# A change to a kernel

A Trainium2 kernel in raw Bass. Each change is traced through the code before it is run; then its result is given, and at the end why.

## The inputs

From the reference program:

~~~python
kernel_name = 'mk_recurrent_d1_jaxref_r8_23be85'
~~~

The reference program's inputs, by name, type and shape:

~~~text
L0_attn_hidden_states: float32 [2, 1024, 512]
L0_attn_w_qkv: float32 [1536, 512]
L0_attn_q_ln_w: float32 [512]
L0_attn_q_ln_b: float32 [512]
L0_attn_k_ln_w: float32 [512]
L0_attn_k_ln_b: float32 [512]
L0_attn_w_out: float32 [512, 512]
L0_ffn_lora_A: float32 [8, 16, 512]
L0_ffn_lora_B: float32 [8, 512, 16]
L0_ffn_W: float32 [512, 512]
L0_ffn_bias: float32 [512]
L0_ffn_lora_weights: float32 [8]
~~~

## The kernel

This version passes the check below. Parts that the changes do not touch are left out, as marked.

~~~python
from contextlib import ExitStack
import concourse.bass as bass
from concourse import mybir
F32 = mybir.dt.float32
F32R = mybir.dt.float32r
BF16 = mybir.dt.bfloat16
ALU = mybir.AluOpType
ACT = mybir.ActivationFunctionType
AX = mybir.AxisListType
P = 128
B, S, D = 2, 1024, 512
H = 32
HD = D // H
DC = D // P
TILES = B * S // P
GT = 4
GROUPS = TILES // GT
SB = S // P
CLIP = 8.0
LN_EPS = 1e-5
NR, LR = 8, 16
LORA_SCALE = 32 / LR
QH = 4
QUADS = B * H // QH
BUFS = 3
PARTS = 3
N_ALIBI = 4 * PARTS
HALF = 64
TERMS = [(0, 0), (0, 1), (1, 0)]
R_DOT = N_ALIBI
R_MAX = R_DOT + len(TERMS) * HD
K_MAX = R_MAX
R_LOW = R_MAX + 2
K_EXP = R_LOW + 1
CW = 512
MASKED = -1e30
TB = 4
assert K_EXP <= HALF
UNITS = [(1, kb) for kb in (0, 7, 1, 6, 2, 5, 3, 4)] + [(0, kb) for kb in (0, 3, 1, 2)]
NU, NU1 = 12, 8
NPROB = 4
LAG = 2
def unit_cols(u):
    c, kb = UNITS[u]
    q0 = max(CW * c, P * kb)
    return q0, CW * (c + 1) - q0
def is_diag(u):
    c, kb = UNITS[u]
    return kb >= 4 * c
def unit_pairs(u):
    return 2 if unit_cols(u)[1] > CW // 2 else 1
DIAG1 = sum(is_diag(u) for u in range(NU1))
DIAG = sum(is_diag(u) for u in range(NU))
def diag_before(u):
    return sum(is_diag(x) for x in range(u))
MAX = [[(0, 0, 0), (0, 4, 1), (1, 0, 0), (1, 4, 1)], [(0, 1, 0), (1, 1, 0)],
# ... lines 57 to 60 left out
def piece_cols(qb, kc):
    return min(CW, P * (qb + 1) - CW * kc)
HEAD = 4
TURN_R, NRED = 18, NMAX + 1
FIRST, LAST = QUADS, 0
def slot_at(r):
    i = HEAD + r - (r > TURN_R)
    return 1 + i // NMAX, i % NMAX
def slot_of_end(end):
    return next(r for r in range(NRED) if r != TURN_R and slot_at(r)[1] == end)
def has_slot(left, r):
    return r == TURN_R or slot_at(r)[0] <= left or left == LAST and r in WO_SLOTS
def has_unit(left, u):
    return left < FIRST if u < NU1 else left >= 1
def spread():
    out, done, cols = [], 0, [unit_cols(u)[1] for u in range(NU)]
    for u in range(NU):
        at = [sum(cols[:u]) + cols[u] * (j + 1) / 2 for j in range(2)]
        for a in at:
            upto = round(NRED * a / sum(cols))
            out.append(range(done, upto))
            done = upto
    return out
SPREAD = spread()
assert SPREAD[-1].stop == NRED
def after_slot(r):
    return min(NU - 1, next((u for u in range(1, NU) if SPREAD[2 * u - 1].stop > r), NU - 1))
ROWS_U = [after_slot(slot_of_end(end) + 2) for end in (END0, END1)]
ROWS_Q = [slot_at(slot_of_end(end))[0] for end in (END0, END1)]
assert ROWS_U[0] != ROWS_U[1]
HEAD_ROWS = int(HEAD > END0)
U_TAKE1 = NU1 - 1 + LAG
U_TAKE0 = LAG - 1
WO_SLOTS = (0, 1)
RING = 7
# ... lines 96 to 115 left out
EXP_AT, ROWS_AT, RED_AT, OWNER, FULL_E = places()
PLACES = -(-len(OWNER) // RING) * RING
FULL_X = FULL_E - 2
def has_rows(left, c):
    return ROWS_Q[c] <= left
def has_place(left, at):
    if at not in OWNER:
        return False
    kind, number = OWNER[at]
    if kind == "red":
        return has_slot(left, number // 2)
    if at in ROWS_AT.values():
        return has_rows(left, 0 if ROWS_AT[0] == at else 1)
    return has_unit(left, max(u for (u, j), first in EXP_AT.items() if first <= at))
def count(left, kind, at=PLACES):
    return sum(OWNER[x][0] == kind for x in range(at) if has_place(left, x))
def exp_base(n, left):
    if left == FIRST:
        return HEAD_ROWS
    if left == LAST:
        return HEAD_ROWS + count(FIRST, "exp") + (QUADS - 2) * FULL_E + count(1, "exp") + FULL_E - count(2, "exp")
    return n * FULL_E + HEAD_ROWS + count(FIRST, "exp")
def red_base(n, left):
    if left == FIRST:
        return HEAD
    if left == LAST:
        return HEAD + (QUADS - 1) * NRED + count(1, "red") // 2
    return (n + 1) * NRED + HEAD
def unit_base(n, left):
    if left == FIRST:
        return 0
    return n * (FULL_X // 2) + sum(unit_pairs(u) for u in range(NU1, NU))
def pairs_before(left, u):
    return sum(unit_pairs(x) for x in range(u) if has_unit(left, x))
assert count(BUFS, "exp") == FULL_E == count(2, "exp") and count(2, "red") == 2 * NRED
assert all(has_place(FIRST, at) for at in range(PLACES - 2 * RING, PLACES) if at in OWNER)
def build(nc, x_in, w_qkv, q_w, q_b, k_w, k_b, w_out, lora_a, lora_b, ffn_w, ffn_bias, lora_w, alibi, out):
    with ExitStack() as ctx:
        sem = lambda name: ctx.enter_context(nc.semaphore(name))
        sb = lambda name, shape, dt: ctx.enter_context(nc.sbuf_tensor(name, shape, dt))
        scratch = {(t, part): nc.dram_tensor(f"{t}{part + 1}_scratch", [B, D, S], F32R, kind="Internal").ap()
                   for t in "qk" for part in range(2)}
        alibi_r = nc.dram_tensor("alibi_scratch", [2, H, N_ALIBI, S], F32R, kind="Internal").ap()
        psum = ctx.enter_context(nc.psum_tensor("psum", [P, 8, 512], F32))
        bank = [psum[:, i, :] for i in range(8)]
        v_all = sb("v_all", [P, QUADS, SB, QH * HD], F32)
        z_all = sb("z_all", [P, TILES, D], F32)
        ident = sb("ident", [P, P], F32)
        mask_q = [sb(f"mask_q{i}", [P, 2 * P], BF16) for i in range(2)]
# ... lines 165 to 169 left out
        turner = Turner(nc, sem, sb, [bank[6], bank[7]], ident, scratch)
        quad_in = QuadLoads(sem, scratch, alibi, alibi_r, ones, low)
        project_stage(nc, sem, bank, turner, quad_in, v_all, z_all, ident, mask_q, mask_k, qT0, kT0, ones,
                      x_in, w_qkv, q_w, q_b, k_w, k_b, lora_a, lora_b, ffn_w, ffn_bias, lora_w)
        attn = v_all
# ... lines 175 to 177 left out
        def stage(pool, n, i, t):
            pool.tensor_copy(at[t % 2].rearrange("p (m f) -> p m f", f=QH * HD),
                             av[:, bass.ds((i >> 1) % B, 1), :, bass.ds((i % 2) * TB + t, 1), :]
                             .rearrange("p a m k f -> p (a m k) f")).then_inc(staged, 1)
        qT = [qT0] + [sb(f"qT{i}", [P, 2, S], F32R) for i in range(1, BUFS)]
        kT = [kT0] + [sb(f"kT{i}", [P, 2, S], F32R) for i in range(1, BUFS)]
        assert (QUADS - 1) % BUFS == 0
        wo_hi = kT[1][:, :, :].rearrange("p a (b d) -> p (a b) d", d=D)
        wo_lo = qT[1][:, :, :].rearrange("p a (b d) -> p (a b) d", d=D)
        attend_stage(nc, sem, bank, turner, quad_in, qT, kT, v_all, ident, mask_q, mask_k, attn, w_out, wo_hi, wo_lo, stage)
        combine_stage(nc, sem, bank, x_in, wo_hi, wo_lo, z_all, at, staged, stage, ident, out)
class Turner:
    UP = 4
    FULL0, LO0, STORE0 = 4, 2, 32
    def __init__(self, nc, sem, sb, qk_bank, ident, scratch):
        self.nc, self.qk_bank, self.ident, self.scratch = nc, qk_bank, ident, scratch
        self.qk = [sb(f"qk{i}", [P, 2, 2, D], F32) for i in range(2)]
        self.full = [sb(f"full{i}", [P, 2, 2 * P], F32) for i in range(2)]
        self.part = [[sb(f"part{x + 1}_{i}", [P, 2, 2 * P], F32R) for i in range(2)] for x in range(2)]
        self.ln = sb("ln", [P, 4, DC], F32)
        self.qk_norm = sem("qk_norm")
        self.qk_turned = sem("qk_turned")
        self.qk_full = sem("qk_full")
        self.qk_hi = sem("qk_hi")
        self.qk_lo = sem("qk_lo")
        self.qk_store = [sem(f"qk_stored{i}") for i in range(2)]
    def tensor(self, pe, n, par, k, pair):
        pe.wait_ge(self.qk_norm, (n >> 2) * 2 + 2)
        pe.wait_ge(self.qk_full, 2 * n - 2 + self.FULL0)
        for x in range(2):
            c = 2 * (k % 2) + x
            for t in range(2):
                mm = pe.transpose(self.qk_bank[par][:, (2 * x + t) * P:(2 * x + t + 1) * P],
                                  self.qk[pair][:, k // 2, t, c * P:(c + 1) * P], self.ident[:, :])
        mm.then_inc(self.qk_turned, 1)
    def scalar(self, act, n, par, k, pair):
        i = k // 2
        act.wait_ge(self.qk_turned, n + 1)
        act.wait_ge(self.qk_lo, n - 1 + self.LO0)
        act.wait_ge(self.qk_store[par], (n >> 1) * 32 + self.STORE0)
        for x in range(2):
            c = 2 * (k % 2) + x
            act.activation(self.full[par][:, x, :], self.qk_bank[par][:, x * 2 * P:(x + 1) * 2 * P], ACT.Identity,
                           bias=self.ln[:, 2 * i + 1, c:c + 1], scale=self.ln[:, 2 * i, c:c + 1]).then_inc(self.qk_full, 1)
        act.wait_ge(self.qk_full, 2 * n + 2 + self.FULL0)
        act.activation(self.part[0][par][:, :, :], self.full[par][:, :, :], ACT.Copy).then_inc(self.qk_hi, 1)
    def gpsimd(self, pool, n, par, k, pair):
        pool.wait_ge(self.qk_hi, n + 1)
        pool.tensor_tensor(self.part[1][par][:, :, :], self.full[par][:, :, :], self.part[0][par][:, :, :].bitcast(F32),
                           ALU.subtract).then_inc(self.qk_lo, 1)
    def sync(self, sp, n, par, k, pair):
        t, c0 = "qk"[k // 2], 2 * (k % 2)
        row, tok = (n >> 4) % B, (n >> 2) % 4
        for x, (ready, start) in enumerate(((self.qk_hi, 0), (self.qk_lo, self.LO0))):
            sp.wait_ge(ready, n + 1 + start)
            dst = self.scratch[t, x][bass.ds(row, 1), c0 * P:(c0 + 2) * P, bass.ds(tok * 2 * P, 2 * P)].bitcast(F32)
            sp.dma_start(dst.rearrange("a (c p) t -> p (a c) t", p=P), self.part[x][par][:, :, :].bitcast(F32))\
              .then_inc(self.qk_store[par], 16)
    def last_pair(self, k):
        return (TILES // 2 - 1) * self.UP + k, k % 2, k, 1
    def stored(self, sp, tiles):
        for par in range(2):
            sp.wait_ge(self.qk_store[par], tiles * 32 + self.STORE0)
class QuadLoads:
    SEM = 16 * 2 * 2 * (len(TERMS) + 1)
    def __init__(self, sem, scratch, alibi, alibi_r, ones, low):
        self.scratch, self.alibi, self.alibi_r, self.ones, self.low = scratch, alibi.bitcast(BF16), alibi_r, ones, low
        self.loaded = [sem(f"qk_loaded{i}") for i in range(BUFS)]
        self.ones_in = sem("ones_in")
        self.ones_set = sem("ones_set")
        self.alibi_in = sem("alibi_in")
    def convert_alibi(self, pool):
        pool.dma_start(self.alibi_r.rearrange("t h r s -> (t h r) s"), self.alibi.rearrange("t h r s -> (t h r) s"))\
            .then_inc(self.alibi_in, 16)
    def load(self, sp, n, s, q, k):
        for tile, t in ((k, 1), (q, 0)):
            for g in range(2):
                r0 = HALF * g
                rows = self.alibi_r[t].bitcast(F32).rearrange("(m p g) r s -> g m r p s", p=2, g=2)[g]
                sp.dma_start(tile[r0:r0 + N_ALIBI, :, :].bitcast(F32), rows[bass.ds(n % (H // QH), 1)]
                             .rearrange("a r p s -> (a r) p s")).then_inc(self.loaded[s], 16)
                for j, term in enumerate(TERMS):
                    src = self.scratch["qk"[t], term[t]].bitcast(F32).rearrange("b (m p g d) s -> g (b m) d p s", p=2, g=2, d=HD)[g]
                    r1 = r0 + R_DOT + HD * j
                    sp.dma_start(tile[r1:r1 + HD, :, :].bitcast(F32), src[bass.ds(n, 1)].rearrange("a d p s -> (a d) p s"))\
                      .then_inc(self.loaded[s], 16)
    def low_rows(self, pool):
        for t in range(2):
            for b in range(SB):
                value = -2.0 ** (6 + 112 - 32 * b) if t == 0 else 2.0 ** (32 * b - 112)
                pool.memset(self.low[t][:, b * P + t * HALF:b * P + (t + 1) * HALF], value).then_inc(self.ones_set, 1)
                pool.memset(self.low[t][:, b * P + (1 - t) * HALF:b * P + (2 - t) * HALF], 0.0).then_inc(self.ones_set, 1)
    ROWS_SET = 1 + 4 * SB
    ROWS_IN = 16 * 2 * 3
    def load_rows(self, sp, q, k):
        for g in range(2):
            r0 = HALF * g + R_MAX
            sp.dma_start(k[r0:r0 + 2, :, :].bitcast(F32).rearrange("r p (a t) -> r (p a) t", t=P),
                         self.ones[:, :].unsqueeze(1).broadcast_to([2, 2 * SB, P])).then_inc(self.ones_in, 16)
            for tile, t in ((q, 0), (k, 1)):
                r1 = HALF * g + R_LOW
                sp.dma_start(tile[r1:r1 + 1, :, :].bitcast(F32), self.low[t][:, :].unsqueeze(1).broadcast_to([1, 2, S]))\
                    .then_inc(self.ones_in, 16)
def project_stage(nc, sem, bank, turner, quad_in, v_all, z_all, ident, mask_q, mask_k, qT0, kT0, ones,
                  x_in, w_qkv, q_w, q_b, k_w, k_b, lora_a, lora_b, ffn_w, ffn_bias, lora_w):
    WG = 4
    with ExitStack() as ctx:
        sb = lambda name, shape, dt: ctx.enter_context(nc.sbuf_tensor(name, shape, dt))
        wt_hi = sb("wt_hi", [P, DC, WG * D], F32R)
        wt_lo = sb("wt_lo", [P, DC, WG * D], F32R)
        w_raw = [z_all[:, 2 * GT:3 * GT, :], z_all[:, 3 * GT:4 * GT, :]]
        w_raw += [turner.qk[i][:, :, :, :].rearrange("p a b d -> p (a b) d") for i in range(2)]
        xt = sb("xt", [P, GT, D], F32)
        xT_hi = [sb(f"xT_hi{i}", [P, DC, P], F32R) for i in range(2)]
        xT_lo = [sb(f"xT_lo{i}", [P, DC, P], F32R) for i in range(2)]
        ln_rows = sb("ln_rows", [4 * DC, P], F32)
        qk, qk_norm = turner.qk, turner.qk_norm
        bias_bc = sb("bias_bc", [P, D], F32)
        la, lbt = z_all[:, GT, :], z_all[:, GT + 1, :]
        lb = z_all[:, GT + 2, :].rearrange("p (t r) -> p t r", t=DC)
        lwb = sb("lwb", [P, NR], F32)
        eps = sb("eps", [P, 1], F32)
        st = sb("st", [P, 3, 6], F32)
        mv = sb("mv", [P, 3, 2], F32)
        sd = sb("sd", [P, 3], F32)
        rs = sb("rs", [P, 3], F32)
        consts = sem("consts")
        x_in_sem = [sem(f"x_loaded{i}") for i in range(GT)]
        w_in_sem = [sem(f"w_loaded{i}") for i in range(WG)]
        lora_in = sem("lora_loaded")
        small_in = sem("small_loaded")
# ... lines 309 to 338 left out
        UP = turner.UP
        LORA, SMALL = 16 * (1 + DC + 1), 16 * 5
        PREP = len(prep_bank)
        vt = v_all[:, :, :, :].rearrange("p (b m) k f -> p b m k f", b=B)
        def groups(eng, body):
            body(0, True, False)
            with eng.Fori(1, GROUPS - 1) as g:
                body(g, False, False)
            body(GROUPS - 1, False, True)
        def units(g, t, first, unit):
            if not (first and t < 2):
                for x in range(2):
                    k = 2 * (t % 2) + x
                    unit((g * 2 + t // 2 - 1) * UP + k, k % 2, k, 1 - t // 2)
        with nc.Block() as block:
            @block.sync
            def _(sp):
                def load_w(g):
                    sp.dma_start(w_raw[g], w_src[g].rearrange("(t p) d -> p t d", p=P)).then_inc(w_in_sem[g], 16)
                def load_x(t):
                    sp.dma_start(xt[:, t, :], xr[t]).then_inc(x_in_sem[t], 16)
# ... lines 360 to 375 left out
                def body(g, first, last):
                    for t in range(GT):
                        if not last:
                            sp.wait_ge(x_turned, g * GT + t + 1)
                            sp.dma_start(xt[:, t, :], xr[bass.ds(g * GT + GT + t, 1)].rearrange("a p d -> (a p) d")).then_inc(x_in_sem[t], 16)
                        units(g, t, first, lambda *unit: turner.sync(sp, *unit))
                        if last and t == 1:
                            turner.stored(sp, SB)
                            sp.wait_ge(quad_in.alibi_in, 16)
                            quad_in.load(sp, 0, 0, qT0, kT0)
                            sp.wait_ge(quad_in.ones_set, quad_in.ROWS_SET)
                            quad_in.load_rows(sp, qT0, kT0)
                groups(sp, body)
            @block.gpsimd
            def _(pool):
# ... lines 391 to 396 left out
                def put(m, row, at, fill):
                    pool.affine_select(out=m, in_=m, compare_op=ALU.not_equal, fill=fill, base=-at,
                                       pattern=[[1, m.shape[1]]], channel_multiplier=-row).then_inc(consts, 1)
# ... lines 400 to 408 left out
                quad_in.convert_alibi(pool)
                pool.memset(ones[:, :], 1.0).then_inc(quad_in.ones_set, 1)
                quad_in.low_rows(pool)
                pool.sem_inc(turner.qk_lo, turner.LO0)
                for i in range(2):
                    pool.sem_inc(turner.qk_store[i], turner.STORE0)
                def body(g, first, last):
                    for t in range(GT):
                        units(g, t, first, lambda *unit: turner.gpsimd(pool, *unit))
# ... lines 418 to 421 left out
                def weights_hi(g):
                    for n in range(g * DC, (g + 1) * DC):
                        act.wait_ge(w_turned, n + 1)
                        act.activation(wt_hi[:, n % DC, g * D:(g + 1) * D], prep_bank[n % PREP][:, :], ACT.Copy).then_inc(w_hi_done, 1)
                def x_deviation(n):
                    act.wait_ge(x_stat, n + 1)
                    act.activation(sd[:, 2:3], mv[:, 2, 1:2], ACT.Sqrt, bias=eps[:, 0:1]).then_inc(x_sd, 1)
                def x_split(n, par):
                    act.wait_ge(x_turned, n + 1)
                    act.activation(xT_hi[par][:, :, :], turn_bank[par][:, :].rearrange("p (c t) -> p c t", c=DC),
                                   ACT.Copy).then_inc(x_hi, 1)
# ... lines 433 to 441 left out
                def body(g, first, last):
                    for t in range(GT):
                        n = g * GT + t
                        nxt = not (last and t == GT - 1)
                        if nxt:
                            x_deviation(n + 1)
                        units(g, t, first, lambda *unit: turner.scalar(act, *unit))
                        act.wait_ge(qk_stat, n + 1)
                        act.activation(sd[:, 0:2], mv[:, 0:2, 1], ACT.Sqrt, bias=eps[:, 0:1]).then_inc(qk_sd, 1)
                        if nxt:
                            x_split(n + 1, (t + 1) % 2)
# ... lines 453 to 473 left out
                def turn_x(n, t):
                    pe.wait_ge(x_norm, n + 1)
                    for c in range(DC):
                        mm = pe.transpose(turn_bank[t % 2][:, c * P:(c + 1) * P], xt[:, t, c * P:(c + 1) * P], ident[:, :])
                    mm.then_inc(x_turned, 1)
                def project(n, t, which, signal):
                    wcols = slice(which * D, (which + 1) * D)
                    terms = [(xT_hi, wt_hi), (xT_hi, wt_lo), (xT_lo, wt_hi)]
                    for j, (a, w) in enumerate(terms):
                        for c in range(DC):
                            mm = pe.matmul(out_bank[which], a[t % 2][:, c, :], w[:, c, wcols],
                                           start=(j == 0 and c == 0), stop=(j == 2 and c == DC - 1))
                    mm.then_inc(signal, 1)
# ... lines 487 to 524 left out
            def _(v):
# ... lines 526 to 528 left out
                CHAIN = 5
                chained = [0]
                def chain(ins, base):
                    chained[0] += 1
                    ins.then_inc(dve, 1)
                    v.wait_ge(dve, base + chained[0])
                def stats(slot, src, base):
                    chain(v.bn_stats(st[:, slot, :], src), base)
                    v.sem_inc(waited, 1)
                    return v.bn_aggr(mv[:, slot, :], st[:, slot, :])
                def x_stats(t, k, base):
                    v.wait_ge(x_in_sem[t], 16 * k)
                    stats(2, xt[:, t, :], base).then_inc(x_stat, 1)
                def x_normalise(n, t, base):
                    v.wait_ge(x_sd, n + 1)
                    chain(v.reciprocal(rs[:, 2:3], sd[:, 2:3]), base)
                    v.tensor_scalar(xt[:, t, :], xt[:, t, :], mv[:, 2, 0:1], rs[:, 2:3], ALU.subtract, ALU.mult).then_inc(x_norm, 1)
                def x_split(n, par):
                    v.wait_ge(x_hi, n + 1)
                    v.tensor_tensor(xT_lo[par][:, :, :], turn_bank[par][:, :].rearrange("p (c t) -> p c t", c=DC),
                                    xT_hi[par][:, :, :].bitcast(F32), ALU.subtract).then_inc(x_lo, 1)
                def weights_lo(g):
                    for n in range(g * DC, (g + 1) * DC):
                        v.wait_ge(w_hi_done, n + 1)
                        v.tensor_tensor(wt_lo[:, n % DC, g * D:(g + 1) * D], prep_bank[n % PREP][:, :],
                                        wt_hi[:, n % DC, g * D:(g + 1) * D].bitcast(F32), ALU.subtract).then_inc(w_lo_done, 1)
# ... lines 555 to 563 left out
                v.wait_ge(lb_turned, 1)
                v.tensor_scalar(lbt[:, :], turn_bank[1][:, :], LORA_SCALE, None, ALU.mult).then_inc(lbt_ready, 1)
                weights_lo(2)
                x_split(0, 0)
                weights_lo(3)
                v.wait_ge(ln_turned, 1)
                for i, scale in enumerate((HD ** -0.5, 1.0)):
                    ins = v.tensor_scalar(turner.ln[:, 2 * i:2 * i + 2, :],
                                          turn_bank[1][:, 2 * i * DC:2 * (i + 1) * DC].rearrange("p (a c) -> p a c", c=DC),
                                          scale, None, ALU.mult)
                ins.then_inc(ln_scaled, 1)
                v.wait_ge(small_in, SMALL)
                before = chained[0]
                def body(g, first, last):
                    for t in range(GT):
                        n = g * GT + t
                        nxt = not (last and t == GT - 1)
                        base = n * CHAIN + before
                        pair = qk[t // 2]
# ... lines 583 to 595 left out
                        half = g >> 1
                        dst = vt[:, bass.ds(half, 1), :, bass.ds((g % 2) * GT + t, 1), :].rearrange("p a m k f -> p (a m k) f")
                        v.tensor_scalar(dst, out_bank[2].rearrange("p (m f) -> p m f", f=QH * HD), -CLIP, CLIP,
                                        ALU.max, ALU.min).then_inc(v_done, 1)
                        if nxt:
# ... lines 601 to 607 left out
                        v.wait_ge(z_out, n + 1)
                        v.tensor_tensor(z_all[:, bass.ds(n, 1), :].rearrange("p a d -> p (a d)"), out_bank[3], bias_bc[:, :],
                                        ALU.add).then_inc(z_done, 1)
                groups(v, body)
def attend_stage(nc, sem, bank, turner, quad_in, qT, kT, v_all, ident, mask_q, mask_k, attn, w_out, wo_hi, wo_lo, stage):
    with ExitStack() as ctx:
        sb = lambda name, shape, dt: ctx.enter_context(nc.sbuf_tensor(name, shape, dt))
        vq = [sb(f"vq{i}", [P, SB, QH, 32], F32) for i in range(BUFS)]
        prob = [sb(f"prob{i}", [P, QH, CW], F32) for i in range(NPROB)]
        oT = [sb(f"oT{i}", [P, CW], F32) for i in range(2)]
        top = sb("top", [P, 2, 2, SB + 4], F32)
        mcol = [sb(f"mcol{i}", [P, 2, 2, 2, 4], F32R) for i in range(2)]
        mrow = [sb(f"mrow{i}", [32, P], F32) for i in range(2)]
        inv = sb("inv", [P, 2 * 4, QH], F32)
        warm = sb("warm", [P, 1], F32)
        wo_raw = turner.qk[0][:, :, :, :].rearrange("p a b d -> p (a b) d")
        ring, out_t = bank[0:RING], bank[RING]
        loaded, LOADS = quad_in.loaded, quad_in.SEM
        v_filled = sem("v_filled")
        v_copied = sem("v_copied")
        red_out = [sem(f"red_out{g}") for g in range(2)]
        red_done = sem("red_done")
        m_chain = sem("m_chain")
        m_cols = [sem(f"m_cols{c}") for c in range(2)]
        m_in = [sem(f"m_in{c}") for c in range(2)]
        rows_out = sem("rows_out")
        exp_out = [sem(f"exp_out{g}") for g in range(2)]
        exp_done = sem("exp_done")
        unit_seen = sem("unit_seen")
        masked = sem("masked")
        pv_done = sem("pv_done")
        o_taken = sem("o_taken")
        inv_done = sem("inv_done")
        wo_in = sem("wo_loaded")
        wo_hi_done = sem("wo_hi_done")
        ROWS_SEM = 16 * 4
        ROWS0, PV0 = 64, 16
        turn_after = {0: 0, 1: 1, 2: 2, 3: 3}
        HRING = RING - 1
        def steps(eng, step):
            step(-1, BUFS - 1, -1, FIRST)
            with eng.Fori(0, QUADS // BUFS - 1) as i:
                for s in range(BUFS):
                    step(i * BUFS + s, s, i, BUFS)
            for n in range(QUADS - QUADS % BUFS - BUFS, QUADS):
                step(n, n % BUFS, n // BUFS, QUADS - 1 - n)
        def unit_number(n, left, u):
            return u - NU1 if left == FIRST else n * NU + (NU - NU1) + u
        def masked_number(n, left, u):
            return diag_before(u) - DIAG1 if left == FIRST else n * DIAG + (DIAG - DIAG1) + diag_before(u)
        def exp_number(n, left, at):
            return exp_base(n, left) + count(left, "exp", at)
        with nc.Block() as block:
            @block.sync
            def _(sp):
                def send_rows(s, c):
                    for g in range(2):
                        for p in range(2):
                            r = HALF * g + R_MAX
                            j = 16 * g + 8 * p
                            sp.dma_start(qT[s][r:r + 2, p, c * CW:(c + 1) * CW].bitcast(F32).rearrange("x (b t) -> x b t", t=P),
                                         mrow[c][j:j + 8, :]).then_inc(m_in[c], 16)
                for k in range(2):
                    turner.sync(sp, *turner.last_pair(k))
                for s in range(1, BUFS):
                    quad_in.load_rows(sp, qT[s], kT[s])
                quad_in.load(sp, 1, 1, qT[1], kT[1])
                for k in range(2, turner.UP):
                    turner.sync(sp, *turner.last_pair(k))
                if HEAD_ROWS:
                    sp.wait_ge(exp_done, 1)
                    send_rows(0, 0)
                quad_in.load(sp, 2, 2, qT[2], kT[2])
                turner.stored(sp, TILES)
                sp.dma_start(wo_raw[:, :, :], w_out.rearrange("(t p) d -> p t d", p=P)).then_inc(wo_in, 16)
                def step(n, s, i, left):
                    for c in sorted(range(2), key=lambda c: ROWS_U[c]):
                        if has_rows(left, c):
                            sp.wait_ge(exp_done, exp_number(n, left, ROWS_AT[c]) + 1)
                            send_rows((s + ROWS_Q[c]) % BUFS, c)
                    if BUFS <= left < FIRST:
                        sp.wait_ge(exp_done, exp_number(n, left, EXP_AT[NU1 - 1, unit_pairs(NU1 - 1) - 1]) + 2)
                        quad_in.load(sp, n + BUFS, s, qT[s], kT[s])
                steps(sp, step)
                sp.wait_ge(m_in[0], ROWS_SEM * QUADS + ROWS0)
                sp.wait_ge(m_in[1], ROWS_SEM * QUADS + ROWS0)
            @block.gpsimd
            def _(pool):
                for c in range(2):
                    pool.sem_inc(m_in[c], ROWS0)
                for k in range(2):
                    turner.gpsimd(pool, *turner.last_pair(k))
                for i in range(BUFS):
                    pool.memset(vq[i][:, :, :, :], 1.0).then_inc(v_filled, 1)
                pool.wait_ge(v_filled, BUFS)
                def copy_v(n, s):
                    pool.tensor_copy(vq[s][:, :, :, 0:HD], v_all[:, bass.ds(n, 1), :, :]
                                     .rearrange("p a k (h d) -> p (a k) h d", h=QH)).then_inc(v_copied, 1)
                for k in range(2, turner.UP):
                    turner.gpsimd(pool, *turner.last_pair(k))
                def step(n, s, i, left):
                    if left >= 1:
                        if left < FIRST:
                            pool.wait_ge(pv_done, unit_number(n - 2, 0, NU1) + PV0)
                        copy_v(n + 1, (s + 1) % BUFS)
                    for u in range(NU):
                        if has_unit(left, u) and is_diag(u):
                            pool.wait_ge(exp_done, exp_number(n, left, EXP_AT[u, unit_pairs(u) - 1]) + 2)
                            pool.sem_inc(unit_seen, 1)
                            pool.affine_select(out=prob[u % NPROB][:, :, 0:P], in_=prob[u % NPROB][:, :, 0:P], compare_op=ALU.is_ge,
                                               fill=0.0, base=0, pattern=[[0, QH], [1, P]], channel_multiplier=-1).then_inc(masked, 1)
                    if left == LAST:
                        pool.wait_ge(red_done, 2 * red_base(n, left) + count(left, "red"))
                        stage(pool, 0, 0, 0)
                steps(pool, step)
            @block.scalar
            def _(act):
                def copy_rows(c, number, src):
                    act.wait_ge(rows_out, number + 1)
                    act.activation(mrow[c][:, :], src[0:32, 0:P], ACT.Copy).then_inc(exp_done, 1)
                for k in range(turner.UP):
                    turner.scalar(act, *turner.last_pair(k))
                act.activation(warm[:, :], ident[:, 0:1], ACT.Exp)
                if HEAD_ROWS:
                    copy_rows(0, 0, ring[2 * HEAD % HRING])
                def take_output(n, left, u, c):
                    act.wait_ge(pv_done, unit_number(n, left, u) + 1 + PV0)
                    act.activation(oT[c][:, :], out_t[:, :], ACT.Copy).then_inc(o_taken, 1)
                def take_weights(n, left, slots):
                    for r in slots:
                        for x in range(2):
                            if left == LAST and r in WO_SLOTS:
                                act.wait_ge(red_out[x], red_base(n, left) + r + 1)
                                act.activation(wo_hi[:, 2 * r + x, :], ring[(RED_AT[r] + x) % RING], ACT.Copy).then_inc(wo_hi_done, 1)
                def step(n, s, i, left):
                    for u in range(NU):
                        for c in range(2):
                            if u == ROWS_U[c] and has_rows(left, c):
                                act.wait_ge(m_in[c], (n + ROWS_Q[c]) * ROWS_SEM + ROWS0)
                                copy_rows(c, 2 * n + 2 + HEAD_ROWS + (ROWS_U[c] > ROWS_U[1 - c]), ring[ROWS_AT[c] % RING])
                        if has_unit(left, u):
                            w, np = unit_cols(u)[1], unit_pairs(u)
                            act.wait_ge(pv_done, unit_number(n, left, u) - NPROB + 1 + PV0)
                            for j in range(np):
                                if j == 1:
                                    take_weights(n, left, SPREAD[2 * u])
                                for g in range(2):
                                    src = ring[(EXP_AT[u, j] + g) % RING]
                                    act.wait_ge(exp_out[g], unit_base(n, left) + pairs_before(left, u) + j + 1)
                                    if np == 2:
                                        act.activation(prob[u % NPROB][:, 2 * j + g, 0:w], src[:, 0:w], ACT.Exp).then_inc(exp_done, 1)
                                    else:
                                        act.activation(prob[u % NPROB][:, g:QH:2, 0:w], src[:, 0:2 * w].rearrange("r (p w) -> r p w", p=2),
                                                       ACT.Exp).then_inc(exp_done, 1)
                            take_weights(n, left, SPREAD[2 * u + 1] if np == 2 else [*SPREAD[2 * u], *SPREAD[2 * u + 1]])
                        if u == U_TAKE0 and left < FIRST:
                            take_output(n, left, -1, 0)
                        if u == U_TAKE1 and left < FIRST:
                            take_output(n, left, NU1 - 1, 1)
                steps(act, step)
            @block.tensor
            def _(pe):
                pe.sem_inc(pv_done, PV0)
                def bank_free(n, left, at):
                    back, of = at - RING, left
                    while True:
                        if back < 0:
                            if of == FIRST:
                                break
                            back, of = back + PLACES, of if of == BUFS else of + 1
# ... lines 778 to 781 left out
                    before = n if of == left and back < at else n - 1
                    if of == FIRST and back < 0:
                        uses = [x for x in range(2 * HEAD + HEAD_ROWS) if x % HRING == at % RING]
                        if at % RING < HRING and uses:
# ... lines 786 to 796 left out
                def maxima_slot(s, pieces, banks, free):
                    qb, kc = pieces[0][1:]
                    w, n, diag = piece_cols(qb, kc), len(pieces), kc == qb // 4
                    def mask(j, g, dst, cols, start, stop):
                        rows = slice(HALF * g, HALF * (g + 1))
                        src = mask_k[j][rows, g, 2 * P - cols:2 * P]
                        if len(dst.shape) == 3:
                            src = src.unsqueeze(1).broadcast_to([HALF, n, cols])
                        return pe.matmul(dst, mask_q[j][rows, P * g:P * (g + 1)], src, start=start, stop=stop)
                    several = diag and n > 1
                    if several:
                        for j in range(2):
                            for g in range(2):
                                if j == 0:
                                    free(g)
                                mask(j, g, banks[g][:, 0:n * w].rearrange("r (n w) -> r n w", n=n), w, j == 0, False)
                    for x, (p, qb, kc) in enumerate(pieces):
                        for g in range(2):
# ... lines 815 to 840 left out
                def apply_v(n, s, left, u):
# ... lines 842 to 853 left out
                    mm.then_inc(pv_done, 1)
                def turn_rows(c, q, dst):
                    pe.wait_ge(m_cols[c], q + 1)
                    pe.transpose(dst[0:32, 0:P], mcol[c][:, :, :, :, :].bitcast(F32).rearrange("p g a x b -> p (g a x b)"),
                                 ident[:, :]).then_inc(rows_out, 1)
                def turn_output(n, left):
                    for c in range(2):
                        at = RED_AT[TURN_R] + c
                        bank_free(n, left, at)
                        if left == FIRST:
                            pe.transpose(ring[at % RING][:, 0:P], ident[:, :], ident[:, :]).then_inc(red_out[c], 1)
                            continue
                        pe.wait_ge(o_taken, 2 * n + 1 + c)
                        for b in range(4):
                            mm = pe.transpose(ring[at % RING][:, b * P:(b + 1) * P], oT[c][:, b * P:(b + 1) * P], ident[:, :])
                        mm.then_inc(red_out[c], 1)
                def turn_out_weights(n, left, r):
                    pe.wait_ge(wo_in, 16)
                    for x in range(2):
                        at = RED_AT[r] + x
                        bank_free(n, left, at)
                        dc = 2 * r + x
                        for t in range(4):
                            mm = pe.transpose(ring[at % RING][:, t * P:(t + 1) * P], wo_raw[:, t, dc * P:(dc + 1) * P], ident[:, :])
                        mm.then_inc(red_out[x], 1)
                pe.wait_ge(loaded[0], LOADS)
                for r in range(HEAD):
                    def head_free(g):
                        if 2 * r + g >= HRING:
                            pe.wait_ge(red_done, 2 * r + g - HRING + 1)
# ... lines 884 to 886 left out
                if HEAD_ROWS:
                    pe.wait_ge(red_done, 2 * HEAD - HRING + 1)
                    turn_rows(0, 0, ring[2 * HEAD % HRING])
                pe.wait_ge(turner.qk_full, turner.UP * TILES + turner.FULL0)
                pe.wait_ge(quad_in.ones_in, quad_in.ROWS_IN * BUFS)
                def step(n, s, i, left):
                    def slots(which):
                        for r in which:
                            if r == TURN_R:
                                turn_output(n, left)
                            elif left == LAST and r in WO_SLOTS:
                                turn_out_weights(n, left, r)
                            elif has_slot(left, r):
                                quad, k = slot_at(r)
                                if k == 0:
                                    pe.wait_ge(loaded[(s + quad) % BUFS], (i + 1 + (s + quad) // BUFS) * LOADS)
                                maxima_slot((s + quad) % BUFS, MAX[k], [ring[(RED_AT[r] + g) % RING] for g in range(2)],
                                            lambda g: bank_free(n, left, RED_AT[r] + g))
                    for u in range(NU):
                        for c in range(2):
                            if u == ROWS_U[c] and has_rows(left, c):
                                bank_free(n, left, ROWS_AT[c])
                                turn_rows(c, n + ROWS_Q[c], ring[ROWS_AT[c] % RING])
                        here = has_unit(left, u)
                        if here and u == 0:
                            pe.wait_ge(m_in[1], (n + 1) * ROWS_SEM + ROWS0)
                        if here and u == NU1:
                            pe.wait_ge(m_in[0], (n + 2) * ROWS_SEM + ROWS0)
                        quad = s if u < NU1 else (s + 1) % BUFS
                        if here:
                            exponents(n, quad, left, u, 0)
                        slots(SPREAD[2 * u])
                        if u >= LAG and has_unit(left, u - LAG):
                            if u - LAG == NU1:
                                pe.wait_ge(v_copied, n + 2)
                            apply_v(n, s if u - LAG < NU1 else (s + 1) % BUFS, left, u - LAG)
                        if u < LAG and left < FIRST:
                            apply_v(n - 1, s, left + 1 if left != BUFS else left, NU + u - LAG)
                        if here and unit_pairs(u) == 2:
                            exponents(n, quad, left, u, 1)
                        slots(SPREAD[2 * u + 1])
                steps(pe, step)
            @block.vector
            def _(v):
                def maxima(slot, banks, pieces):
                    p, qb, kc = pieces[0]
                    w, n, e = piece_cols(qb, kc), len(pieces), SB * kc + qb - 4 * kc
                    for g in range(2):
# ... lines 935 to 940 left out
                        else:
                            dst, src = top[:, g, :, 0:SB + 1:SB], src.rearrange("r (p e w) -> r p e w", p=2, e=2)
                        v.tensor_reduce(dst, src, AX.X, ALU.max).then_inc(red_done, 1)
                def split(c, chain, slots):
                    v.wait_ge(red_done, 2 * slots)
                    if c == 1:
                        v.tensor_tensor(top[:, :, :, 4:8], top[:, :, :, 4:8], top[:, :, :, 8:12], ALU.max).then_inc(m_chain, 1)
                        chain += 1
                        v.wait_ge(m_chain, chain)
                    m = top[:, :, :, 4 * c:4 * c + 4]
                    hi, lo = (mcol[c][:, :, :, x, :] for x in range(2))
                    v.tensor_scalar(hi, m, -1.0, None, ALU.mult).then_inc(m_chain, 1)
                    v.wait_ge(m_chain, chain + 1)
                    v.scalar_tensor_tensor(out=lo, in0=m, scalar=-1.0, in1=hi.bitcast(F32), op0=ALU.mult, op1=ALU.subtract)\
                     .then_inc(m_cols[c], 1)
                def normalise(n, slot, banks):
                    for c in range(2):
                        v.wait_ge(red_out[c], slot + 1)
                        o = banks[c].rearrange("p (b h x) -> p b h x", b=4, h=QH)
                        v.reciprocal(inv[:, 4 * c:4 * c + 4, :], o[:, :, :, HD]).then_inc(inv_done, 1)
                        v.wait_ge(inv_done, 2 * n + c + 1)
                        dst = attn[:, bass.ds(n, 1), 4 * c:4 * c + 4, :].rearrange("p a b (h d) -> p (a b) h d", h=QH)
                        v.tensor_tensor(dst, o[:, :, :, 0:HD], inv[:, 4 * c:4 * c + 4, :].unsqueeze(3).broadcast_to([P, 4, QH, HD]),
                                        ALU.mult).then_inc(red_done, 1)
                def reduce(slot, banks, quad, k):
                    maxima(slot, banks, MAX[k])
                    if k == END0:
                        split(0, 3 * quad, slot + 1)
                    if k == END1:
                        split(1, 3 * quad + 1, slot + 1)
                for r in range(HEAD):
                    reduce(r, [ring[(2 * r + g) % HRING] for g in range(2)], 0, r)
                def step(n, s, i, left):
                    for r in range(NRED):
                        if not has_slot(left, r):
                            continue
                        slot = red_base(n, left) + count(left, "red", RED_AT[r]) // 2
                        banks = [ring[(RED_AT[r] + g) % RING] for g in range(2)]
                        if r == TURN_R:
                            if left == FIRST:
                                for c in range(2):
                                    v.wait_ge(red_out[c], slot + 1)
                                    v.memset(inv[:, 4 * c:4 * c + 4, :], 0.0).then_inc(red_done, 1)
                            else:
                                normalise(n, slot, banks)
                        elif left == LAST:
                            for x in range(2):
                                dc = 2 * r + x
                                v.wait_ge(wo_hi_done, dc + 1)
                                v.tensor_tensor(wo_lo[:, dc, :], banks[x], wo_hi[:, dc, :].bitcast(F32), ALU.subtract).then_inc(red_done, 1)
                        else:
                            quad, k = slot_at(r)
                            reduce(slot, banks, n + quad, k)
                steps(v, step)
def combine_stage(nc, sem, bank, x_in, wo_hi, wo_lo, z_all, at, staged, stage, ident, out):
    with ExitStack() as ctx:
        sb = lambda name, shape, dt: ctx.enter_context(nc.sbuf_tensor(name, shape, dt))
# ... lines 998 to 1017 left out
        def tiles(eng, step):
            with eng.Fori(0, TILES // TB - 1) as i:
                for t in range(TB):
                    step(i * TB + t, i, t, TB)
            i = TILES // TB - 1
            for t in range(TB):
                step(i * TB + t, i, t, TB - 1 - t)
        with nc.Block() as block:
            @block.sync
            def _(sp):
                for t in range(2):
                    sp.dma_start(xc[t][:, :], xr[t]).then_inc(x_loaded[t], 16)
                def step(n, i, t, left):
                    sp.wait_ge(y_done, n + 1 + Y0)
                    sp.dma_start(yr[bass.ds(n, 1)].rearrange("a p d -> (a p) d"), y[t % 2][:, :]).then_inc(y_stored[t % 2], 16)
                    if left >= 2:
                        sp.dma_start(xc[t % 2][:, :], xr[bass.ds(n + 2, 1)].rearrange("a p d -> (a p) d")).then_inc(x_loaded[t % 2], 16)
                tiles(sp, step)
                for t in range(2):
                    sp.wait_ge(y_stored[t], 16 * TILES // 2 + 16)
            @block.gpsimd
            def _(pool):
                def step(n, i, t, left):
                    if left:
                        pool.wait_ge(a_turned, n + A0)
                        stage(pool, n + 1, i + (t + 1) // TB, (t + 1) % TB)
                tiles(pool, step)
            @block.scalar
            def _(act):
                def cut(n, t):
                    act.wait_ge(a_turned, n + 1 + A0)
                    act.activation(aT_hi[t % 2][:, :, :], turn_bank[t % 2][:, :].rearrange("p (c t) -> p c t", c=DC),
                                   ACT.Copy).then_inc(a_hi, 1)
                cut(0, 0)
                def step(n, i, t, left):
                    act.wait_ge(y_done, n - 1 + Y0)
                    act.activation(gate[t % 2][:, :], z_all[:, bass.ds(n, 1), :].rearrange("p a d -> p (a d)"),
                                   ACT.Silu).then_inc(gated, 1)
                    if left:
                        cut(n + 1, t + 1)
# ... lines 1058 to 1062 left out
                def turn_tile(n, t):
                    pe.wait_ge(staged, n + 1)
                    for c in range(DC):
                        mm = pe.transpose(turn_bank[t % 2][:, c * P:(c + 1) * P], at[t % 2][:, c * P:(c + 1) * P], ident[:, :])
                    mm.then_inc(a_turned, 1)
                turn_tile(0, 0)
                def step(n, i, t, left):
                    if left:
                        turn_tile(n + 1, t + 1)
                    pe.wait_ge(a_hi, n + 1)
                    pe.wait_ge(a_lo, n + 1)
                    pe.wait_ge(multiplied, n - 1 + MUL0)
                    for j, (a, w) in enumerate([(aT_hi, wo_hi), (aT_hi, wo_lo), (aT_lo, wo_hi)]):
                        for c in range(DC):
                            mm = pe.matmul(out_bank[t % 2][:, :], a[t % 2][:, c, :], w[:, c, :],
                                           start=(j == 0 and c == 0), stop=(j == 2 and c == DC - 1))
                    mm.then_inc(projected, 1)
# ... lines 1080 to 1086 left out
                def cut(n, t):
                    v.wait_ge(a_hi, n + 1)
                    v.tensor_tensor(aT_lo[t % 2][:, :, :], turn_bank[t % 2][:, :].rearrange("p (c t) -> p c t", c=DC),
                                    aT_hi[t % 2][:, :, :].bitcast(F32), ALU.subtract).then_inc(a_lo, 1)
                cut(0, 0)
                def step(n, i, t, left):
                    if left:
                        cut(n + 1, t + 1)
                    v.wait_ge(projected, n + 1)
                    v.wait_ge(gated, n + 1)
                    v.tensor_tensor(prod[t % 2][:, :], out_bank[t % 2][:, :], gate[t % 2][:, :], ALU.mult).then_inc(multiplied, 1)
                    v.wait_ge(multiplied, n + 1 + MUL0)
                    v.wait_ge(x_loaded[t % 2], (i * 2 + t // 2) * 16 + 16)
                    v.wait_ge(y_stored[t % 2], (i * 2 + t // 2) * 16 + 16)
                    v.tensor_tensor(y[t % 2][:, :], prod[t % 2][:, :], xc[t % 2][:, :], ALU.add).then_inc(y_done, 1)
                tiles(v, step)
_INS = ['L0_attn_hidden_states', 'L0_attn_w_qkv', 'L0_attn_q_ln_w', 'L0_attn_q_ln_b', 'L0_attn_k_ln_w', 'L0_attn_k_ln_b',
# ... lines 1104 to 1109 left out
    rows = _np.empty((2, H, N_ALIBI, S), _np.float32)
    for h in range(H):
        left = _np.float32(slopes[h])
# ... lines 1113 to 1120 left out
def kernel(**inputs):
# ... lines 1122 to 1127 left out
    for name in _INS:
        a = _np.ascontiguousarray(inputs[name])
        arrays[f"in_{name}_dram"] = a
        args.append(nc.dram_tensor(f"in_{name}_dram", a.shape, _mybir.dt.from_np(a.dtype), kind="ExternalInput").ap())
    rows = alibi_rows()
    arrays["alibi_dram"] = rows
    args.append(nc.dram_tensor("alibi_dram", rows.shape, _mybir.dt.uint16, kind="ExternalInput").ap())
    args.append(nc.dram_tensor("out_0_dram", (B, S, D), _mybir.dt.float32, kind="ExternalOutput").ap())
# ... lines 1136 to 1139 left out
~~~

## The check

Each version is built for the chip and then run in the instruction-level simulator with its race detector on. The run must end, and the outputs must be finite and agree with the reference within bounds. A version can fail by a data race, a semaphore race, a deadlock, NaN or inf, wrong values, a read of memory that it has not written, or a refusal by the build. The simulator fills memory that was never written with NaN and refuses most reads of bytes that still belong to an earlier tile.

## Change 1, to the kernel above

~~~diff
--- before.py
+++ after.py
@@ -249,18 +249,23 @@
     def convert_alibi(self, pool):
         pool.dma_start(self.alibi_r.rearrange("t h r s -> (t h r) s"), self.alibi.rearrange("t h r s -> (t h r) s"))\
             .then_inc(self.alibi_in, 16)
-    def load(self, sp, n, s, q, k):
+    def load(self, sp, n, s, q, k, under_way=None):
+        begun = 0
+        def begin(dst, src):
+            nonlocal begun
+            if under_way is not None and begun >= under_way:
+                sp.wait_ge(self.loaded[s], 16 * (begun - under_way + 1))
+            sp.dma_start(dst.bitcast(F32), src).then_inc(self.loaded[s], 16)
+            begun += 1
         for tile, t in ((k, 1), (q, 0)):
             for g in range(2):
                 r0 = HALF * g
                 rows = self.alibi_r[t].bitcast(F32).rearrange("(m p g) r s -> g m r p s", p=2, g=2)[g]
-                sp.dma_start(tile[r0:r0 + N_ALIBI, :, :].bitcast(F32), rows[bass.ds(n % (H // QH), 1)]
-                             .rearrange("a r p s -> (a r) p s")).then_inc(self.loaded[s], 16)
+                begin(tile[r0:r0 + N_ALIBI, :, :], rows[bass.ds(n % (H // QH), 1)].rearrange("a r p s -> (a r) p s"))
                 for j, term in enumerate(TERMS):
                     src = self.scratch["qk"[t], term[t]].bitcast(F32).rearrange("b (m p g d) s -> g (b m) d p s", p=2, g=2, d=HD)[g]
                     r1 = r0 + R_DOT + HD * j
-                    sp.dma_start(tile[r1:r1 + HD, :, :].bitcast(F32), src[bass.ds(n, 1)].rearrange("a d p s -> (a d) p s"))\
-                      .then_inc(self.loaded[s], 16)
+                    begin(tile[r1:r1 + HD, :, :], src[bass.ds(n, 1)].rearrange("a d p s -> (a d) p s"))
     def low_rows(self, pool):
         for t in range(2):
             for b in range(SB):
@@ -671,20 +676,22 @@
                     turner.sync(sp, *turner.last_pair(k))
                 for s in range(1, BUFS):
                     quad_in.load_rows(sp, qT[s], kT[s])
-                quad_in.load(sp, 1, 1, qT[1], kT[1])
+                quad_in.load(sp, 1, 1, qT[1], kT[1], under_way=3)
                 for k in range(2, turner.UP):
                     turner.sync(sp, *turner.last_pair(k))
                 if HEAD_ROWS:
                     sp.wait_ge(exp_done, 1)
                     send_rows(0, 0)
-                quad_in.load(sp, 2, 2, qT[2], kT[2])
-                turner.stored(sp, TILES)
-                sp.dma_start(wo_raw[:, :, :], w_out.rearrange("(t p) d -> p t d", p=P)).then_inc(wo_in, 16)
                 def step(n, s, i, left):
                     for c in sorted(range(2), key=lambda c: ROWS_U[c]):
                         if has_rows(left, c):
                             sp.wait_ge(exp_done, exp_number(n, left, ROWS_AT[c]) + 1)
                             send_rows((s + ROWS_Q[c]) % BUFS, c)
+                    if left == FIRST:
+                        quad_in.load(sp, 2, 2, qT[2], kT[2])
+                        turner.stored(sp, TILES)
+                    if left == 1:
+                        sp.dma_start(wo_raw[:, :, :], w_out.rearrange("(t p) d -> p t d", p=P)).then_inc(wo_in, 16)
                     if BUFS <= left < FIRST:
                         sp.wait_ge(exp_done, exp_number(n, left, EXP_AT[NU1 - 1, unit_pairs(NU1 - 1) - 1]) + 2)
                         quad_in.load(sp, n + BUFS, s, qT[s], kT[s])
~~~

### Trace

1. Hunks, in order.
 - `load` gains `under_way` and a helper `begin`, which may put `sp.wait_ge(self.loaded[s], 16 * (begun - under_way + 1))` before a DMA. It touches `loaded[s]`, `qT[s]`, `kT[s]`, the scratch tensors and `alibi_r`.
 - The two `dma_start` calls of `load` now go through `begin`.
 - `quad_in.load(sp, 1, 1, qT[1], kT[1], under_way=3)`: only this call is throttled.
 - The load of quad 2 and `turner.stored(sp, TILES)` move into the step with `left == FIRST`, after the row sends.
 - The `wo_raw` DMA moves into the step with `left == 1`. It touches `turner.qk[0]` and `wo_in`.

2. Are the bytes and the count of `load` unchanged? The loops give 2 tiles x 2 halves x (1 + 3) = 16 DMAs, each adding 16, so 256. `SEM = 16 * 2 * 2 * (len(TERMS) + 1)` is 256 as well. The destination is bitcast inside `begin`. The scratch source is bitcast in the `src` line and the alibi source in the `rows` line, so both keep their views. With `under_way=None` no wait is emitted. That covers load 0 in the projection stage, load 2 and the loop loads. `nonlocal begun` is bound before use. The counts close.

3. Does the tensor engine still wait for whole loads? It uses `pe.wait_ge(loaded[0], LOADS)` and `(i + 1 + (s + quad) // BUFS) * LOADS`, always a multiple of 256. For buffer 1 in the first step i = -1, s = 2, quad = 2: (-1 + 1 + 4 // 3) * 256 = 256. The next load of that buffer is issued only after `exp_done` shows that the old contents have been used. These waits sit at full counts.

4. Now the new waits, by hand, for s = 1.
 - `begun` = 0, 1, 2: three DMAs start (the alibi rows of kT[1] in half 0, then two terms), with no wait.
 - `begun` = 3: wait for `loaded[1] >= 16`, with three DMAs of +16 each outstanding.
 - `begun` = 4: wait for >= 32, with four issued. `begun` = 8: wait for >= 96, with eight issued, 128 in all.
 - `begun` = 15: wait for >= 208, with fifteen issued, 240 in all.
 So every one of the thirteen waits has a threshold 32 below the sum of what has been issued to the semaphore.

5. Can different increments meet the wait for 16? The three DMAs go out on the SP queue with nothing between them. The Trainium skill ("DMA: Bandwidth & Descriptors") says that completion is not FIFO per issuing engine. It also says that the semaphore counts up to sixteen independent +1 writes per DMA, so when two DMAs in flight share one semaphore a threshold can be filled by parts of the later one. Here 16 may be reached by DMA 0 alone, by DMA 1 or 2 alone, or by a mixture. The threshold is not tied to one set of increments. This matches the semaphore race in the check: a wait that different increments can meet.

6. Is the wait harmless because no data hangs on it? As to data, yes. The sixteen transfers write disjoint rows: r0..r0+11 for alibi and three blocks of 16 from r0+12, in two halves of two tiles. The reader waits for 256. Thus no stale read follows, and the values would be right. A semaphore race, however, is its own failure in the check and does not need a data conflict.

7. Does any other printed wait sit below the outstanding sum, so that this form would be in use already? `qk_store[par]` is awaited at (n >> 1) * 32 + 32, when both stores of all earlier units of that parity are due and the next ones depend on the scalar engine. `m_in[c]` is awaited at multiples of `ROWS_SEM` = 64, after four DMAs. `ones_in` is awaited at `ROWS_IN * BUFS`. `x_in_sem` is one semaphore per slot with one DMA in flight. All are full counts, so the new waits introduce a form that these lines do not contain.

8. Does moving load 2 deadlock? FIRST = 16, n = -1, s = 2. The tensor engine in this step uses `slot_at(r)`, i = 4 + r - (r > 18), so the quad is 1 or 2, meaning buffers (2+1)%3 = 0 and (2+2)%3 = 1. NRED = NMAX + 1 keeps i below 2 * NMAX. Buffer 2 is not read. Units 8..11 use `(s + 1) % BUFS` = 0. The row sends go to `(s + ROWS_Q[c]) % BUFS`, buffer 0 or 1. So SP's waits on `exp_done` there need loads 0 and 1 and the three `load_rows`, all issued before, but not load 2. Load 2 is then issued, and its first reader is step n = 0 (quad 2, buffer 2, value 256). No cycle is visible; `bank_free` is left out, but SP does not enter it by a printed line.

9. Is the data of load 2 stored in time? Its index 2 lies in batch 0, since each batch has eight quads. Load 0 already followed `turner.stored(sp, SB)`, in the same SP program, which covers batch 0. Batch 1 begins at index 8, loaded at n = 5, after `turner.stored(sp, TILES)` in the first step. This closes.

10. The `wo_raw` move: `steps` runs n = 0..11 with left = 3, then n = 12..15 with left 3, 2, 1, 0. The DMA is issued once, at n = 14, so `wo_in` reaches 16. The tensor engine waits for it in `turn_out_weights`, only at left = 0. SP's row wait at left = 1 depends on work of that step, not on `wo_in`. The earlier readers of `turner.qk[0]` lie behind `turner.stored(sp, TILES)` on SP. This closes.

11. Weighing: both moves hold, and data coverage holds. The fault is the throttle in load 1. Its first instance, `loaded[1] >= 16` with three 16-increments outstanding, is present on every schedule and comes early in the attention stage. The remaining doubt is whether the detector treats DMAs of one queue as ordered in completion; the skill's account says they are not. The forecast is a semaphore race on `qk_loaded1`.

Verdict before the run: it fails with a semaphore race (chance of passing: 14 in 100).

### Result

The version failed with a semaphore race.

~~~text
SemaphoreRace: SP (I-2652) waits for semaphore $108 qk_loaded1 >= 16, which can be met by SP (I-2648) (incremented it to 16) and also by SP (I-2650) (incremented it to 48): on hardware the wait may pass after either.
~~~

## Trying a fix

Steps 4 and 5 found it: I-2652 is the wait for `loaded[1]` >= 16 at `begun` = 3, met by the DMA of I-2648 or I-2650. A repair needs thresholds equal to everything issued, so it waits for `16 * begun` at every `under_way`-th DMA.

~~~diff
--- before.py
+++ after.py
@@ -254,6 +254,6 @@
         def begin(dst, src):
             nonlocal begun
-            if under_way is not None and begun >= under_way:
-                sp.wait_ge(self.loaded[s], 16 * (begun - under_way + 1))
+            if under_way is not None and begun and begun % under_way == 0:
+                sp.wait_ge(self.loaded[s], 16 * begun)
             sp.dma_start(dst.bitcast(F32), src).then_inc(self.loaded[s], 16)
             begun += 1
~~~

The waits now come at `begun` = 3, 6, 9, 12 and 15, for 48, 96, 144, 192 and 240, each the whole sum issued. Later increments are ordered after the wait, and at most three DMAs of the load are under way. The total stays 256. SP waits only for its own DMAs, so no cycle arises. The risk left is a fault in the two moves, which steps 8 to 10 found sound except for left-out lines. Chance of passing: 91 in 100.

The patched version passed the check.

The pass confirms the five full-count waits together with both moves; the patched version was not run on a chip. It cures the race and keeps the limit of three. It gives up the sliding overlap, since each batch of three drains before the next starts. "A repair needs thresholds equal to everything issued" holds while the DMAs share one semaphore and no other wait orders them; one semaphore per DMA under way would also serve.

## Why change 1 failed

An increment that a wait did not count is safe if it is ordered after the wait, or after the increments that the wait counted. Sharing the SP queue gives neither, as the Trainium skill's DMA page on completion order bears out. Before the change, `load` had no wait inside, and its readers waited for the whole `LOADS`.

On a chip an early pass would only loosen the throttle: the DMAs write disjoint rows.

The trace in hindsight. The forecast was right, and steps 4, 5 and 6, which decide the case, hold. Step 7 asked about any other printed wait and missed `turner.stored(sp, SB)` in the projection stage. It waits for 8 * 32 + 32 = 288 on each `qk_store[par]` when 12 units of each parity have been issued, 416 in all. That wait is safe for another reason: the scalar engine's `act.wait_ge(self.qk_store[par], (n >> 1) * 32 + self.STORE0)` holds the stores of each later unit until all stores of the earlier units of its parity have landed. Step 8 rested partly on left-out lines (`bank_free`, and the definition of `NMAX`). The result settles step 11's doubt for this wait: the detector does not take the increments that these DMAs of one queue make to one semaphore as landing in order. The patched version keeps the moved load of quad 2, the moved `turner.stored(sp, TILES)` and the moved `wo_raw` DMA, so its pass agrees with steps 8 to 10 under the check, though it tested no move alone.

To carry over. When a change throttles several DMAs that share one semaphore, compare each wait's threshold with the sum of all increments issued by then. Unless another wait already holds the later DMAs until the earlier ones have landed, a smaller value does not identify which DMA finished, even when all were issued from one queue.
